# A change to a kernel

A Trainium2 kernel in raw Bass. Each change is traced through the code before it is run; then its result is given, and at the end why.

## The inputs

The reference program's inputs, by name, type and shape:

~~~text
L0_attn_x: float32 [2, 2048, 256]
L0_attn_Wq: float32 [3, 256, 256]
L0_attn_bq: float32 [3, 256]
L0_attn_Wk: float32 [3, 256, 256]
L0_attn_bk: float32 [3, 256]
L0_attn_Wv: float32 [3, 256, 256]
L0_attn_bv: float32 [3, 256]
L0_attn_Wo: float32 [3, 256, 256]
L0_attn_bo: float32 [3, 256]
L0_attn_omega: float32 [3, 16, 8]
L0_attn_ln1_g: float32 [3, 256]
L0_attn_ln1_b: float32 [3, 256]
L0_attn_ln2_g: float32 [3, 256]
L0_attn_ln2_b: float32 [3, 256]
L0_attn_W1: float32 [3, 256, 1024]
L0_attn_bf1: float32 [3, 1024]
L0_attn_W2: float32 [3, 1024, 256]
L0_attn_bf2: float32 [3, 256]
L0_ffn_wqkv: float32 [2, 256, 1536]
L0_ffn_q_scale: float32 [2, 64]
L0_ffn_k_scale: float32 [2, 64]
L0_ffn_wo: float32 [2, 512, 256]
L0_ffn_ln_g: float32 [2, 256]
L0_ffn_ln_b: float32 [2, 256]
L0_ffn_w1: float32 [2, 256, 1364]
L0_ffn_b1: float32 [2, 1364]
L0_ffn_w2: float32 [2, 682, 256]
L0_ffn_b2: float32 [2, 256]
L0_c: float32 [2, 256]
L0_wmod: float32 [256, 1536]
~~~

## The kernel

This version passes the check below. Parts that the changes do not touch are left out, as marked.

~~~python
from contextlib import ExitStack
import numpy as np
import concourse.bass as bass
from concourse import mybir
F = mybir.dt.float32
FR = mybir.dt.float32r
ALU = mybir.AluOpType
ACT = mybir.ActivationFunctionType
AX = mybir.AxisListType
NT, NC, D = 32, 8, 256
NG = 3 * NC
EPS = 1e-5
NEG = -1e30
HID = 682
SUB = 129
# ... lines 16 to 21 left out
def plan():
    o = []
    def weights(l, *names):
        for nm in names:
            o.extend(("wload", l, nm, p) for p in range(PIECE[nm]))
# ... lines 27 to 46 stand in the diff
        on_()
# ... lines 48 to 75 stand in the diff
        if g // NC < 2:
# ... lines 77 to 90 stand in the diff
        def weigh(t):
            j = t // 2
            if t % 2 == 0 and (4 * g + j) % 16:
                o.append(("inter", g, j))
            o.append(("sums", g, t))
# ... lines 96 to 107 stand in the diff
            if t == 5:
                o.append(("atl", g, 0))
            if t % 2 == 0 and (4 * g + t // 2) % 16 != 15:
                o.append(("state", g, t // 2))
            if t == 6:
                o.extend([("wo", g, 0), ("ln1", g, 0)])
            if t == 7:
                o.extend([("ln1n", g, 0), ("ln1g", g, 0)])
            if t in (2, 3, 6, 7):
                o.extend([("rec", g, t // 4, 2 * (t % 2)), ("rec", g, t // 4, 2 * (t % 2) + 1)])
# ... lines 118 to 123 stand in the diff
            o.extend(fill.pop(0))
        o.extend(pieces)
        weigh(7)
    def pieces_of(l, *names):
        return [[("wload", l, nm, p)] for nm in names for p in range(PIECE[nm])]
    o.extend([("consts",), ("cin",), ("pin", 0), ("pst", 0), ("pn", 0), ("mod",)])
    o.extend([("rows", 0)])
    weights(0, "wq", "wk")
# ... lines 132 to 138 stand in the diff
        nxt = g + 1 if g + 1 < NG else None
        ahead, later = [], []
        if l == 0 and c + 2 < NC:
            ahead = [[("pin", c + 2)], [("pst", c + 2)], [("pn", c + 2)], [("pm", c + 2)]]
        if g == 0:
            ahead += pieces_of(0, "w1", "w2")
        if c == NC - 1 and l < 2:
            ahead += pieces_of(l + 1, "wq", "wk", "wv")
            later = pieces_of(l + 1, "wo")
        if c == NC - 1 and l == 2:
            ahead += pieces_of(3, "wqkv")[:3]
# ... lines 150 to 160 stand in the diff
        for p in range(PIECE["wqkv"]):
            if not (l == 0 and p < 3):
                o.append(("wload", 3 + 2 * l, "wqkv", p))
        o.append(("rowsB", l))
# ... lines 165 to 176 left out
def attention(o, l):
    u0 = NT * l
    first, last = u0, u0 + NT - 1
    def has(u):
        return first <= u <= last
# ... lines 182 to 233 stand in the diff
    def turn(c):
        o.extend([("ft", l, c, 0), ("ft", l, c, 1)])
    norm(0)
    turn(0)
# ... lines 238 to 240 left out
        for hb in range(6):
# ... lines 242 to 253 left out
EVENTS = {
    "cin": ["cin"], "mod": ["mod_x", "mod_s", "mod_b", "mod_pe"], "mod2": ["mod2"],
    "rows": ["om"], "pst": ["p_ag", "p_rs"], "pn": ["p_n"], "pm": ["p_m0", "p_m1"],
    "xt": ["xt_pe", "xt_hi", "xt_lo"], "xb": ["xb"], "proj": ["proj_pe", "proj"], "feat": ["feat_pe", "feat"],
    "vp": ["vp_pe", "vp"], "kt": ["kt_pe", "kt"], "scan": ["scan", "qz"], "den": ["den_pe", "den"], "rec": ["rec"],
    "pairs": ["pairs_pe", "mask"], "sums": ["sums_pe"], "att": ["att", "at_hi"], "atl": ["at_lo"],
    "state": ["state_pe", "sbd"], "wo": ["wo_pe", "wo"],
# ... lines 261 to 269 stand in the diff
def events_of(kind, key):
    out = list(EVENTS.get(kind, ()))
    if kind == "fln":
        out = ["fln_ag", "fln_rs"] if len(key) == 1 else ["fs_ag", "fs_rs"]
    if kind == "up":
# ... lines 275 to 284 stand in the diff
def build(nc, ctx, ins, out):
    order = plan()
    count, nth = {}, {}
    staged = [tuple(key) for kind, *key in order if kind == "wload"]
# ... lines 289 to 294 left out
    S = {ev: ctx.enter_context(nc.semaphore("s_" + ev)) for ev in count}
    def on(ev, *key):
        return S[ev], nth[(ev, *key)]
# ... lines 298 to 303 left out
    TH, TL = sb("TH", [128, 2, 2, 4 * SUB], FR), sb("TL", [128, 2, 2, 4 * SUB], FR)
    R = sb("R", [128, 6, 512], FR)
    G = sb("G", [128, 25, 512])
# ... lines 307 to 346 left out
    REC = G[:, 24, :]
# ... lines 348 to 376 left out
    TAKES = {"xt": "xt_lo", "proj": "proj", "feat": "feat", "vp": "vp", "kt": "kt", "pairs": "mask", "den": "den",
             "wo": "wo", "ht": "ht_lo", "up": "relu",
             "bx": "bx_lo", "bq": "bq_a", "bkk": "bk_n", "bv": "bv", "bt": None, "bs": "sm_a", "bw": None,
             "bwo": "bwo",
             "ft": "ft_lo", "fgate": "gelu", "fup": "fgg"}
    ring, former, at = [4, 5, 6, 7], {}, 0
    for kind, *key in order:
        if kind == "phase":
# ... lines 385 to 398 stand in the diff
        return on(*held[(kind, *key)])
    def has_former(kind, *key):
        return held[(kind, *key)] is not None
# ... lines 402 to 442 left out
        for at, n, q, _ in w_src(ph, nm, p):
# ... lines 444 to 467 left out
    def wt(nm, a, n):
        o = REG[nm] + a
        return WH[:, o:o + n], WL[:, o:o + n]
# ... lines 471 to 474 left out
    def pair(ap):
        return ap.rearrange("p (t d) -> p t d", t=2)
# ... lines 477 to 507 left out
        lc, hb = divmod(n, 6)
# ... lines 509 to 513 left out
        if kind in ("pst", "ln1", "ln2", "fln"):
# ... lines 515 to 518 left out
    def walk(todo):
        for kind, *key in order:
            if kind in todo:
                todo[kind](*key)
    def tensor(e):
        def mm(o, l, r, start):
            return e.matmul(o, l, r, start=start, stop=True, skip_group_check=True)
        def mm3(o, l, r, start):
            mm(o, l[0], r[0], start)
            mm(o, l[0], r[1], False)
            return mm(o, l[1], r[0], False)
        def tr(o, i):
            return e.transpose(o, i, IDN)
        def turned(s, k, a, n):
            return TH[:, s, k, a:a + n], TL[:, s, k, a:a + n]
        def bank_free(*step):
            if has_former(*step):
                e.wait_ge(*given_back(*step))
# ... lines 537 to 539 left out
        def mod():
# ... lines 541 to 547 left out
        def xt(g, k):
# ... lines 549 to 558 left out
            i.then_inc(S["xt_pe"], 1)
        def proj(g, i):
            l, nm, m = g // NC, "wq" if i < 2 else "wk", i % 2
            if i == 0:
                e.wait_ge(*on("xt_lo", g, 1))
            if g % NC == 0:
                weights_ready(l, nm)
# ... lines 566 to 572 stand in the diff
            e.wait_ge(*on("proj", g, i))
            if g % NC == 0 and i == 0:
                e.wait_ge(*on("om", l))
            bank_free("feat", g, i)
            mm(P("feat", g, i), OM[:, l % 2, :], QF(i), True)
            mm(P("feat", g, i), HM, SQ(i), False).then_inc(S["feat_pe"], 1)
        def vp(g, i):
            if g % NC == 0:
                weights_ready(g // NC, "wv")
            bank_free("vp", g, i)
# ... lines 583 to 589 stand in the diff
            e.wait_ge(*on("feat", g, 3))
            bank_free("kt", g, i)
            p = P("kt", g, i)
# ... lines 593 to 596 left out
        def pairs(g, t):
            j, cols = t // 2, slice(128 * (t // 2), 128 * (t // 2) + 128)
# ... lines 599 to 608 left out
        def half_free(g, j):
            if j % 2 == 0:
                if g or j:
                    e.wait_ge(*on("att", *half_before(g, j // 2)))
# ... lines 613 to 634 left out
        def state(g, j):
            tile = 4 * g + j
            if j % 2 == 0:
                e.wait_ge(*on("kt", g, j // 2))
# ... lines 639 to 647 left out
        def den(g, i):
# ... lines 649 to 653 left out
        def wo(g, i):
            e.wait_ge(*on("at_lo", g, i))
            if g % NC == 0:
                weights_ready(g // NC, "wo")
            bank_free("wo", g, i)
# ... lines 659 to 665 stand in the diff
            e.wait_ge(*on("ln1g", g, i))
            bank_free("ht", g, i)
            for k in range(2):
                for j in range(2):
                    t = tr(pair(P("ht", g, i))[:, k, 128 * j:128 * j + 128], Z(g, i)[:, D * j + 128 * k:D * j + 128 * k + 128])
            t.then_inc(S["ht_pe"], 1)
        def up(g, hb):
            if hb == 0:
                e.wait_ge(*on("ht_lo", g, 1))
                if g % NC == 0:
# ... lines 676 to 682 stand in the diff
                if g:
                    e.wait_ge(*on("fin", g - 1, 1))
                if g % NC == 0:
# ... lines 686 to 692 left out
        def bx(u):
            l, t = divmod(u, NT)
            if t % 4 == 0:
                if l == 0:
                    e.wait_ge(*on("fm0", 2 * NC + t // 4, 0))
                    e.wait_ge(*on("fm1", 2 * NC + t // 4, 1))
                else:
                    e.wait_ge(*on("fe", 0, t // 4, 1))
            bank_free("bx", u)
            for k in range(2):
                i = tr(P("bx", u)[:, 128 * k:128 * k + 128], X[:, t, 128 * k:128 * k + 128])
            i.then_inc(S["bx_pe"], 1)
# ... lines 705 to 709 left out
        def bq(u):
            l, t = divmod(u, NT)
            e.wait_ge(*on("bx_lo", u))
            if t == 0:
                weights_ready(3 + 2 * l, "wqkv")
            bank_free("bq", u)
            qkv(P("bq", u), u, 0).then_inc(S["bq_pe"], 1)
        def bkk(u):
            bank_free("bkk", u)
            qkv(P("bkk", u), u, 512).then_inc(S["bk_pe"], 1)
        def bv(u):
            bank_free("bv", u)
            qkv(P("bv", u), u, 1024).then_inc(S["bv_pe"], 1)
        def bt(u, i):
            e.wait_ge(*(on("brot", u, i)))
            bank_free("bt", u, i)
            p = P("bt", u, i)
            for hp in range(4):
                t = tr(p[:, 128 * hp:128 * hp + 128], QS(i)[:, 128 * hp:128 * hp + 128])
# ... lines 729 to 736 stand in the diff
                hp = 128 * (2 * n + i)
                for kb in range(0 if u % 16 else 1, 2):
                    for par in range(2):
# ... lines 740 to 743 left out
            t.then_inc(S["bs_pe"], 1)
        def bw(u, q):
            e.wait_ge(*on("bp", u, q))
            bank_free("bw", u, q)
            p = P("bw", u, q)
            for i in range(2):
                for kb in range(0 if u % 16 else 1, 2):
                    a = 256 * i + 128 * kb
                    t = tr(p[:, a:a + 128], PR(q)[:, a:a + 128])
            t.then_inc(S["bw_pe"], 1)
        def bm(u, n):
            if n == 0:
                e.wait_ge(*on("bv", u))
                if u % NT:
                    e.wait_ge(*on("bo_v", u - 1))
# ... lines 759 to 767 left out
            t.then_inc(S["bm_pe"], 1)
        def bwo(u):
            l, t = divmod(u, NT)
            e.wait_ge(*on("bo_v", u))
            if t == 0:
                weights_ready(3 + 2 * l, "woB")
            bank_free("bwo", u)
            r = 2 * (u % 3)
            for i in range(4):
                t = mm3(P("bwo", u)[:, 0:256], (R[:, r, 128 * i:128 * i + 128], R[:, r + 1, 128 * i:128 * i + 128]),
                        wt("woB", 256 * i, 256), i == 0)
            t.then_inc(S["bwo_pe"], 1)
        def ft(l, c, k):
# ... lines 781 to 783 left out
                t = tr(P("ft", l, c, k)[:, 128 * j:128 * j + 128], tile_of(lambda i: ZS(c, i), j)[:, 128 * k:128 * k + 128])
            t.then_inc(S["ft_pe"], 1)
        def fgate(l, c, hb):
# ... lines 787 to 794 left out
        def fup(l, c, hb):
# ... lines 796 to 799 left out
        def fdn(l, c, hb):
            if hb == 0:
                if c >= 2:
                    e.wait_ge(*on("fe", l, c - 2, 1))
# ... lines 804 to 812 left out
        def phase(i):
            if i in (1, 3):
                e.wait_ge(*on("bwo", NT * (i // 2) + NT - 1))
                e.wait_ge(*on("bo_v", NT * (i // 2) + NT - 1))
            elif i == 0:
                e.wait_ge(*on("fin", NG - 1, 1))
                e.wait_ge(*on("sbd", NG - 1, 2))
                e.wait_ge(*on("att", NG - 1, 1))
            else:
                e.wait_ge(*on("fe", 0, NC - 1, 1))
# ... lines 823 to 826 left out
    def scalar(e):
# ... lines 828 to 832 left out
        def mod():
            e.wait_ge(s_c, 32)
            af(CT[:, 4:8], CT[:, 0:4], ACT.Exp, scale=-1.0).then_inc(S["mod_x"], 1)
        def turn_hi(step, key, slot, pe, hi):
# ... lines 837 to 847 stand in the diff
            if g % NC == 0 and i == 0:
                e.wait_ge(*rows_ready(l))
            if i < 2:
# ... lines 851 to 856 left out
            af(SQ(i), p, ACT.Square, bias=col).then_inc(S["proj"], 1)
        def feat(g, i):
# ... lines 859 to 864 left out
            if i < 2:
                af(FQ(m, 0), p, ACT.Exp, bias=BLN)
                af(FQ(m, 1), p, ACT.Exp, bias=BEV)
                af(FQ(m, 2), p, ACT.Exp, bias=BOD).then_inc(S["feat"], 1)
            else:
                af(FK(m), p, ACT.Exp, bias=BLN).then_inc(S["feat"], 1)
        def kt(g, i):
            e.wait_ge(*on("kt_pe", g, i))
            e.wait_ge(*on("feat_pe", g, 3))
            e.copy(QF(i), P("kt", g, i)).then_inc(S["kt"], 1)
        def den(g, i):
            e.wait_ge(*on("den_pe", g, i))
            if g or i:
                e.wait_ge(*on("at_lo", *half_before(g, i)))
# ... lines 879 to 901 stand in the diff
            if u % NT >= 3:
# ... lines 903 to 909 stand in the diff
            e.copy(QS(0), P("bq", u))
# ... lines 911 to 917 stand in the diff
            af(SQB(1), P("bkk", u), ACT.Square).then_inc(S["bk_a"], 1)
        def bl(u):
            s = SM[:, u % 4, :]
            e.wait_ge(*on("bk_s", u))
            own[0] += 1
# ... lines 923 to 941 stand in the diff
            e.wait_ge(*on("sm_v", u, q))
            if u % NT:
                e.wait_ge(*on("bw_pe", u - 1, q))
            for i in range(2):
                h = 4 * n + 2 * i + par
# ... lines 947 to 955 stand in the diff
            if u % 16:
                e.copy(PT(q), P("bw", u, q)).then_inc(S["bw_a"], 1)
            else:
                e.copy(pair(PT(q))[:, :, 128:256], pair(P("bw", u, q))[:, :, 128:256]).then_inc(S["bw_a"], 1)
        def bo(u):
            e.wait_ge(*on("bm_pe", u, 1))
            if u % NT >= 3:
                e.wait_ge(*on("bwo_pe", u - 3))
            e.copy(R[:, 2 * (u % 3), :], PS[:, 7, :]).then_inc(S["bo_a"], 1)
        def ft(l, c, k):
# ... lines 966 to 969 left out
        def fgate(l, c, hb):
# ... lines 971 to 976 left out
            af(GG(n), P("fgate", l, c, hb), ACT.Gelu, bias=BC[:, (l + 1) % 2, 8 + hb:9 + hb]).then_inc(S["gelu"], 1)
        def phase(i):
            if i in (1, 3):
                e.wait_ge(*on("bwo", NT * (i // 2) + NT - 1))
                e.wait_ge(*on("bo_v", NT * (i // 2) + NT - 1))
            elif i == 0:
                e.wait_ge(*on("fm0", NG - 1, 0))
                e.wait_ge(*on("fm1", NG - 1, 1))
# ... lines 985 to 992 stand in the diff
            own[0] += 1
            i.then_inc(own_v, 1)
# ... lines 995 to 997 left out
        def tt(o, a, b, op):
            return e.tensor_tensor(o, a, b, op)
# ... lines 1000 to 1047 left out
        def mod():
# ... lines 1049 to 1086 left out
        def pm(c):
# ... lines 1088 to 1090 left out
            n = mark(tt(pair(PB(1)), pair(PB(1)), bcast(MOD[:, b, D:2 * D], 2), ALU.mult))
            e.wait_ge(own_v, n)
            tt(xpair(c, 1), pair(PB(1)), bcast(MOD[:, b, 0:D], 2), ALU.add).then_inc(S["p_m1"], 1)
        def turn_lo(step, key, slot, hi, lo):
            e.wait_ge(*on(hi, *key))
# ... lines 1096 to 1106 stand in the diff
                e.wait_ge(s_ones, 1)
            if g % NC == 0 and i == 0:
                e.wait_ge(*rows_ready(l))
            e.wait_ge(*on("vp_pe", g, i))
# ... lines 1111 to 1116 left out
        def scan(g, m):
            e.wait_ge(*on("feat", g, 2 + m))
# ... lines 1119 to 1124 left out
        def rec(g, i, q):
            if q == 0:
                e.wait_ge(*on("den", g, i))
# ... lines 1128 to 1137 left out
        def att(g, i):
            e.wait_ge(*on("rec", g, i, 3))
            e.wait_ge(*on("sums_pe", g, 4 * i + 3))
            tt(REC, PS[:, 3, :], REC, ALU.mult).then_inc(S["att"], 1)
# ... lines 1142 to 1148 stand in the diff
            tt(SBD[:, new, :, :], pair(PS[:, 2, 0:256]), bcast(BM, 2), ALU.mult).then_inc(S["sbd"], 1)
        def wo(g, i):
            e.wait_ge(*on("wo_pe", g, i))
            e.wait_ge(*on("xb", g))
            if g >= 2 and i == 0:
                e.wait_ge(*on("zdone", g - 2, 1))
            tt(pair(Z(g, i)), pair(P("wo", g, i)), xpair(g % NC, i), ALU.add).then_inc(S["wo"], 1)
# ... lines 1156 to 1160 left out
        def ln1n(g, i):
            e.wait_ge(*on("ln1_rs", g, i))
            z = ztiles(g)[2 * i:2 * i + 2]
            scaled(z, z, mv("ln1", g, i)).then_inc(S["ln1n"], 1)
        def up(g, hb):
# ... lines 1166 to 1171 left out
            if low_half_on_vector(hb):
                e.wait_ge(*on("rh", g, hb))
                tt(R[:, r + 1, :], HF(n), R[:, r, :].bitcast(F), ALU.subtract).then_inc(S["lo_v"], 1)
        def fin(g, i):
            e.wait_ge(*on("dn_pe", g, 7))
            e.wait_ge(*on("hb2", g))
            tt(Z(g, i), PS[:, i, :], Z(g, i), ALU.add).then_inc(S["fin"], 1)
        def ln2(g):
            e.wait_ge(*on("fin", g, 1))
            stats(ztiles(g), ln_slot("ln2", (g,)), "ln2_ag")
        def ln2n(g):
            e.wait_ge(*on("ln2_rs", g))
            scaled(ztiles(g), ztiles(g), mv("ln2", g)).then_inc(S["ln2n"], 1)
        def fln(*key):
# ... lines 1186 to 1188 left out
                stats([[tile_of(PB, j)] for j in range(4)], ln_slot("fln", key), "fln_ag")
            else:
                l, c = key
                e.wait_ge(*on("bwo", NT * l + 4 * c + 3))
# ... lines 1193 to 1196 left out
        def fn(g):
            c = g % NC
            e.wait_ge(*on("fln_rs", g))
            scaled([[tile_of(PB, j)] for j in range(4)], [[X[:, 4 * c + j, :]] for j in range(4)], mv("fln", g)).then_inc(S["fn"], 1)
        def fm(g, i):
            if i == 0:
                return
            b, c = g % NC // 4, g % NC
            e.wait_ge(*on("fn", g))
# ... lines 1206 to 1212 stand in the diff
               TH[:, 0, :, a + 1:a + 129].bitcast(F), ALU.subtract)
            if u % NT >= 4:
                e.wait_ge(*on("bv_pe", u - 4))
            if u % 16 == 0:
                e.memset(TH[:, 0, 1, a:a + 1].bitcast(F), 0.0)
                e.memset(TL[:, 0, 1, a:a + 1].bitcast(F), 0.0).then_inc(S["bx_lo"], 1)
            else:
                b = SUB * ((u - 1) % 4) + 128
# ... lines 1221 to 1234 stand in the diff
            e.wait_ge(own_v, n)
            ts(s[:, 0:16], s[:, 0:16], 1e-24, None, ALU.max).then_inc(S["bk_s"], 1)
        def bn(u):
            s = SM[:, u % 4, :]
            y, t = s[:, 16:32], s[:, 32:48]
            e.wait_ge(*on("bl", u))
# ... lines 1241 to 1245 left out
            if u % NT:
                e.wait_ge(*on("bt_pe", u - 1, 1))
            e.wait_ge(own_v, n)
# ... lines 1249 to 1262 stand in the diff
            e.wait_ge(*on("bs_pe", u, n))
            for i in range(2):
                o = p[:, 256 * i + a0:256 * i + 256]
# ... lines 1266 to 1274 stand in the diff
            if u % 16:
# ... lines 1276 to 1282 stand in the diff
        def bol(u):
# ... lines 1284 to 1290 stand in the diff
        def fnn(l, c):
            e.wait_ge(*on("fs_rs", l, c))
            if c >= 2:
                e.wait_ge(*on("ft_pe", l, c - 2, 1))
            z = [tile_of(lambda i: ZS(c, i), j) for j in range(4)]
            scaled(shifted(c), [[a[:, 0:128], a[:, 128:256]] for a in z], mv("fln", l, c)).then_inc(S["fnn"], 1)
        def ft(l, c, k):
            turn_lo("ft", (l, c, k), c % 2, "ft_hi", "ft_lo")
        def fup(l, c, hb):
# ... lines 1300 to 1303 left out
            stt(GG(n), P("fup", l, c, hb), BC[:, (l + 1) % 2, hb:hb + 1], GG(n), ALU.add, ALU.mult).then_inc(S["fgg"], 1)
# ... lines 1305 to 1308 left out
            if low_half_on_vector(hb):
                e.wait_ge(*on("frh", l, c, hb))
                tt(R[:, r + 1, :], GG(n), R[:, r, :].bitcast(F), ALU.subtract).then_inc(S["flo_v"], 1)
        def fe(l, c, i):
            e.wait_ge(*on("fdn_pe", l, c, 5))
            e.wait_ge(*on("fxb", l, c))
            tt(xpair(c, i), pair(PS[:, 2 * (c % 2) + i, :]), xpair(c, i), ALU.add).then_inc(S["fe"], 1)
        def phase(i):
            if i in (1, 3):
                e.wait_ge(*on("bwo", NT * (i // 2) + NT - 1))
                e.wait_ge(*on("bwo_pe", NT * (i // 2) + NT - 1))
            elif i == 0:
                e.wait_ge(*on("fm0", NG - 1, 0))
                e.wait_ge(*on("fm1", NG - 1, 1))
                e.wait_ge(s_const[3], 16)
                e.wait_ge(s_xp, 16 * 2 * NC)
            else:
                e.wait_ge(*on("fe", 0, NC - 1, 1))
# ... lines 1327 to 1334 stand in the diff
        def mark(i):
            own[0] += 1
            i.then_inc(own_p, 1)
            return own[0]
        def tt(o, a, b, op):
            return e.tensor_tensor(o, a, b, op)
# ... lines 1341 to 1348 left out
        def rowsB(l):
# ... lines 1350 to 1352 left out
            else:
                e.wait_ge(*on("relu", NG - 1, 7))
# ... lines 1355 to 1363 left out
        def rsqrt(kind, key, ag, rs, tiles=4):
# ... lines 1365 to 1375 left out
        def pm(c):
# ... lines 1377 to 1381 left out
            tt(xpair(c, 0), pair(PB(0)), bcast(MOD[:, b, 0:D], 2), ALU.add).then_inc(S["p_m0"], 1)
        def xb(g):
            l = g // NC
            e.wait_ge(*on("xt_pe", g, 1))
# ... lines 1386 to 1389 left out
            t.then_inc(S["xb"], 1)
# ... lines 1391 to 1399 left out
        def ln1g(g, i):
            L = g // NC % 2
            e.wait_ge(*on("ln1n", g, i))
            gain(pair(Z(g, i)), BB[:, L, 2, :], BB[:, L, 3, :]).then_inc(S["ln1g"], 1)
        def hb2(g):
# ... lines 1405 to 1407 left out
            t.then_inc(S["hb2"], 1)
        def up(g, hb):
# ... lines 1410 to 1414 left out
            tt(R[:, r + 1, :], HF(n), R[:, r, :].bitcast(F), ALU.subtract).then_inc(S["lo_p"], 1)
        def ln2(g):
            rsqrt("ln2", (g,), "ln2_ag", "ln2_rs")
        def ln2g(g, i):
            L = g // NC % 2
            q = pair(Z(g, i))
            e.wait_ge(*on("ln2n", g))
# ... lines 1422 to 1424 left out
        def fx(g, i):
            L, b = g // NC % 2, g % NC // 4
            q, o = pair(Z(g, i)), pair(PB(i))
            e.wait_ge(*on("ln2n", g))
# ... lines 1429 to 1435 left out
        def fln(*key):
# ... lines 1437 to 1440 left out
        def fm(g, i):
# ... lines 1442 to 1444 left out
            e.wait_ge(*on("fn", g))
            gain(xpair(c, 0), MOD[:, b, 4 * D:5 * D], MOD[:, b, 3 * D:4 * D]).then_inc(S["fm0"], 1)
        def btab(u):
# ... lines 1448 to 1451 left out
            tt(t, t, QSB[:, u // NT, :], ALU.mult).then_inc(S["tab"], 1)
        def brot(u, i):
            q, o, T0 = heads(QS(i)), heads(T2(i)), 128 * i
            e.wait_ge(*(on("bk_n", u) if i else on("bq_a", u)))
            e.wait_ge(*on("tab", u))
            tt(o[:, :, 0:32], q[:, :, 32:64], bcast(TB[:, u % 3, T0 + 64:T0 + 96], 8), ALU.mult)
            n = mark(tt(o[:, :, 32:64], q[:, :, 0:32], bcast(TB[:, u % 3, T0 + 96:T0 + 128], 8), ALU.mult))
            e.wait_ge(*(on("bk_v", u) if i else on("bq_v", u)))
            e.wait_ge(own_p, n)
            tt(QS(i), SQB(i), T2(i), ALU.add).then_inc(S["brot"], 1)
        def bp(u, q):
            s, h, a0 = SM[:, u % 4, :], 4 * (q // 2) + q % 2, 0 if u % 16 else 128
            p = pair(PR(q))[:, :, a0:256]
            e.wait_ge(*on("rden", u, q))
            tt(p, p, s[:, 56 + h:59 + h:2].unsqueeze(2).broadcast_to([128, 2, 256 - a0]), ALU.mult).then_inc(S["bp"], 1)
        def fg(l, c, i):
# ... lines 1468 to 1470 left out
            e.wait_ge(*on("fnn", l, c))
            gain(pair(ZS(c, i)), BB[:, L, 0, :], BB[:, L, 1, :]).then_inc(S["fg"], 1)
        def fxb(l, c):
            e.wait_ge(*on("fnn", l, c))
# ... lines 1475 to 1477 left out
        def fup(l, c, hb):
# ... lines 1479 to 1483 left out
            tt(R[:, r + 1, :], GG(n), R[:, r, :].bitcast(F), ALU.subtract).then_inc(S["flo_p"], 1)
        def fo(l, c, i):
            b, q, o = c // 4, xpair(c, i), pair(XO(c, i))
            e.wait_ge(*on("fe", l, c, i))
# ... lines 1488 to 1491 left out
        def phase(i):
            if i in (1, 3):
                e.wait_ge(*on("bwo", NT * (i // 2) + NT - 1))
            elif i == 0:
                e.wait_ge(*on("fm0", NG - 1, 0))
                e.wait_ge(*on("fm1", NG - 1, 1))
                e.wait_ge(s_xp, 16 * 2 * NC)
            else:
                e.wait_ge(*on("fe", 0, NC - 1, 1))
# ... lines 1501 to 1503 left out
    def sync(e):
# ... lines 1505 to 1520 left out
        def pin(c):
# ... lines 1522 to 1524 left out
            for i in range(2):
                e.dma_start(pair(PB(i)), x_d[4 * c + 2 * i:4 * c + 2 * i + 2].rearrange("t p d -> p t d")).then_inc(s_xin, 16)
        def rows(l):
# ... lines 1528 to 1533 left out
            for i, nb in enumerate(("bv", "bo", "ln1_g", "ln1_b", "ln2_g", "ln2_b", "bf2")):
                e.dma_start(BB[:, l % 2, i, :], ins["L0_attn_" + nb][l:l + 1, :].broadcast_to([128, D])).then_inc(s, 16)
# ... lines 1536 to 1542 left out
        def rowsB(l):
            s, L = s_rowsB[l], (l + 1) % 2
            e.wait_ge(s_bz, l + 1)
            e.wait_ge(*(on("zdone", NG - 1, 1) if l else on("zdone", 2 * NC - 1, 1)))
            if l == 0:
                e.wait_ge(*on("sums_pe", NG - 1, 7))
                e.wait_ge(*on("state_pe", NG - 1, 2))
# ... lines 1550 to 1553 left out
            for i, nm in enumerate(("ln_g", "ln_b", "b2")):
                e.dma_start(BB[:, L, i, :], ins["L0_ffn_" + nm][l:l + 1, :].broadcast_to([128, D])).then_inc(s, 16)
# ... lines 1556 to 1573 left out
        def xl(g):
# ... lines 1575 to 1578 left out
            else:
                e.wait_ge(s_xp, 32 * c)
                e.wait_ge(*on("fn", g - 1))
            for i in range(2):
                e.dma_start(pair(PB(i)), x_d[4 * c + 2 * i:4 * c + 2 * i + 2].rearrange("t p d -> p t d")).then_inc(s_xin, 16)
# ... lines 1584 to 1588 left out
        def btab(u):
# ... lines 1590 to 1595 left out
        def bwo(u):
            l, t = divmod(u, NT)
            b, r = divmod(t, 16)
            e.wait_ge(*on("bwo", u))
            e.dma_start(xs_d[l][b, 1 + 128 * r:129 + 128 * r, :], X[:, t, 128:256]).then_inc(s_xs[t // 4], 16)
# ... lines 1601 to 1621 left out
        def phase(i):
# ... lines 1623 to 1641 left out
    def _(e):
        tensor(e)
    @block.scalar
    def _(e):
        scalar(e)
    @block.vector
    def _(e):
        vector(e)
    @block.gpsimd
    def _(e):
        gpsimd(e)
    @block.sync
    def _(e):
# ... lines 1655 to 1665 left out
    before = np.where(i[None, :] >= i[:, None], 0.0, NEG).astype(f)
# ... lines 1667 to 1696 left out
~~~

## The check

Each version is built for the chip and then run in the instruction-level simulator with its race detector on. The run must end, and the outputs must be finite and agree with the reference within bounds. A version can fail by a data race, a semaphore race, a deadlock, NaN or inf, wrong values, a read of memory that it has not written, or a refusal by the build. The simulator fills memory that was never written with NaN and refuses most reads of bytes that still belong to an earlier tile. The race detector takes semaphore waits and drains, with what follows from them, as order. Queue order serves between TensorE's matmuls and transposes, except in the row-tile case below; on another engine it does not order a compute instruction's write after an earlier compute instruction's read, whatever the distance. It also counts as data races, when nothing orders them, two engines on one PSUM bank and 32-partition quadrant, reads included; two matmuls from different row tiles of one tiling mode into one bank and quadrant; and two Pool instructions in which different Q7 cores both read or both write the same 16 partitions, the cores being counted from each operand's start partition. A wait on an engine's compute instruction covers its earlier compute instructions. Most reads of SBUF or PSUM bytes last written under another tensor's name are refused, padding included.

## Change 1, to the kernel above

~~~diff
--- before.py
+++ after.py
@@ -27,20 +27,17 @@
     def prologue(c):
         o.extend([("pin", c), ("pst", c), ("pn", c), ("pm", c)])
     def front(g):
-        return [[("proj", g, 0)], [("proj", g, 1)], [("feat", g, 0)], [("proj", g, 2)], [("feat", g, 1), ("proj", g, 3)],
+        return [[("proj", g, 0)], [("proj", g, 1)], [("feat", g, 0)], [("proj", g, 2)], [("feat", g, 1)], [("proj", g, 3)],
                 [("feat", g, 2), ("vp", g, 0), ("scan", g, 0)], [("feat", g, 3), ("vp", g, 1), ("scan", g, 1)]]
     def tail(g, last, nxt, fill):
         fill = list(fill)
         ahead = front(nxt) if nxt is not None else []
-        def on_(n=1):
-            for _ in range(n):
-                if ahead:
-                    o.extend(ahead.pop(0))
+        def on_():
+            if ahead:
+                o.extend(ahead.pop(0))
         def more():
             if fill:
                 o.extend(fill.pop(0))
-        if nxt is not None:
-            o.append(("xb", nxt))
         on_()
         if g is not None:
             o.append(("atl", g, 1))
@@ -48,28 +45,25 @@
         if g is not None:
             o.extend([("wo", g, 1), ("ln1", g, 1)])
         on_()
+        if g is not None:
+            o.extend([("ln1n", g, 1), ("ln1g", g, 1)])
         if last is not None:
             o.extend([("fin", last, 0), ("fin", last, 1)])
-        if g is not None:
-            o.extend([("ln1n", g, 1), ("ln1g", g, 1)])
         on_()
         more()
+        on_()
+        on_()
         if last is not None:
             o.append(("ln2", last))
-        on_()
-        if last is not None:
-            o.append(("ln2n", last))
-        on_()
         more()
         on_()
         if g is not None:
             o.extend([("ht", g, 0), ("ht", g, 1)])
+        on_()
+        if last is not None:
+            o.append(("ln2n", last))
         if nxt is not None:
             o.extend([("kt", nxt, 0), ("kt", nxt, 1)])
-        if g is not None:
-            o.append(("hb2", g))
-        if last is not None:
-            second_norm(last)
         while fill:
             more()
     def second_norm(g):
@@ -77,14 +71,14 @@
             o.extend([("ln2g", g, 0), ("ln2g", g, 1)])
         else:
             o.extend([("xl", g), ("fx", g, 0), ("fx", g, 1), ("xst", g), ("fln", g), ("fn", g), ("fm", g, 0), ("fm", g, 1)])
-    def units(g, ffn, nxt, fill):
+    def units(g, ffn, last, nxt, fill):
         fill = list(fill)
         pieces = []
         if ffn is not None:
-            pieces = [("up", ffn, 0), ("up", ffn, 1)]
-            for hb in range(2, 8):
-                pieces += [("dn", ffn, hb - 2), ("up", ffn, hb)]
-            pieces += [("dn", ffn, 6), ("dn", ffn, 7)]
+            pieces = [("up", ffn, 0), ("up", ffn, 1), ("up", ffn, 2)]
+            for hb in range(3, 8):
+                pieces += [("dn", ffn, hb - 3), ("up", ffn, hb)]
+            pieces += [("dn", ffn, 5), ("dn", ffn, 6), ("dn", ffn, 7)]
         def piece():
             if pieces:
                 o.append(pieces.pop(0))
@@ -96,12 +90,16 @@
             if t % 4 == 3:
                 o.append(("att", g, t // 4))
         if g is None:
+            if last is not None:
+                second_norm(last)
+            if ffn is not None:
+                o.append(("hb2", ffn))
             o.extend(pieces)
             return
         for t in range(8):
             o.append(("pairs", g, t))
             if t == 7 and nxt is not None:
-                o.extend([("xt", nxt, 0), ("xt", nxt, 1)])
+                o.extend([("xt", nxt, 0), ("xt", nxt, 1), ("xb", nxt)])
             piece()
             if t in (1, 5):
                 o.append(("den", g, t // 4))
@@ -118,6 +116,10 @@
             piece()
             if t:
                 weigh(t - 1)
+            if t == 2 and last is not None:
+                second_norm(last)
+            if t == 5 and ffn is not None:
+                o.append(("hb2", ffn))
             if t % 2 and fill:
                 o.extend(fill.pop(0))
         while fill:
@@ -132,7 +134,7 @@
     o.extend([("pm", 0), ("mod2",), ("pin", 1), ("pst", 1), ("pn", 1), ("pm", 1)])
     weights(0, "wv")
     o.append(("rows", 1))
-    o.extend([("xt", 0, 0), ("xt", 0, 1)])
+    o.extend([("xt", 0, 0), ("xt", 0, 1), ("xb", 0)])
     tail(None, None, 0, [pieces_of(0, "wo")[0]])
     for g in range(NG):
         l, c = divmod(g, NC)
@@ -150,11 +152,11 @@
         if g and c == 0:
             w = pieces_of(l, "w1", "w2")
             later = [sum(w[:4], []), sum(w[4:], [])]
-        if c == 0 and l == 1:
+        if c == 1 and l == 1:
             later += [[("rows", 2)]]
-        units(g, g - 1 if g else None, nxt, ahead)
+        units(g, g - 1 if g else None, g - 2 if g > 1 else None, nxt, ahead)
         tail(g, g - 1 if g else None, nxt, later)
-    units(None, NG - 1, None, [])
+    units(None, NG - 1, NG - 2, None, [])
     o.extend([("fin", NG - 1, 0), ("fin", NG - 1, 1), ("ln2", NG - 1), ("ln2n", NG - 1)])
     second_norm(NG - 1)
     for l in range(2):
@@ -182,52 +184,73 @@
     def put(u, *step):
         if has(u):
             o.append((step[0], u) + step[1:])
-    put(first, "bx")
-    put(first + 1, "bx")
-    put(first + 2, "bx")
-    for u in (first, first + 1):
-        put(u, "btab")
-        put(u, "bq")
-        put(u, "brot", 0)
-        put(u, "bkk")
-        put(u, "bl")
-        put(u, "bn")
-        put(u, "brot", 1)
-        put(u, "bv")
-        put(u, "bt", 0)
-        if u == first:
-            put(u, "bt", 1)
-    for u in range(first, last + 3):
+    def turn(u):
+        put(u, "bx")
+        put(u, "bxa")
+        put(u, "bxl")
+    def project(u):
+        for step in ("btab", "bq", "bqa", "bqv", ("brot", 0), "bkk", "bka", "bkv", "bl", "bn", ("brot", 1), "bv", "bva",
+                     ("bt", 0), "bqt"):
+            put(u, *(step if isinstance(step, tuple) else (step,)))
+    for u in range(first, first + 3):
+        turn(u)
+    project(first)
+    put(first, "bt", 1)
+    put(first, "bkt")
+    project(first + 1)
+    for u in range(first, last + 2):
         put(u, "bs", 0)
-        put(u, "sm", 0)
-        put(u, "sm", 1)
         put(u + 1, "bt", 1)
+        put(u + 2, "bq")
+        put(u - 1, "bw", 2)
+        put(u - 1, "bw", 3)
+        put(u, "bs", 1)
+        put(u + 2, "bkk")
+        put(u - 1, "bm", 1)
+        put(u + 2, "bv")
+        put(u + 3, "bx")
+        put(u, "bw", 0)
+        put(u, "bw", 1)
+        put(u - 1, "bwo")
+        put(u + 2, "bt", 0)
+        put(u, "bm", 0)
+        put(u + 1, "bkt")
+        put(u, "se", 0)
+        put(u - 1, "bwa", 3)
+        put(u + 2, "bqa")
+        put(u, "se", 1)
+        put(u - 1, "bo")
+        put(u + 2, "bka")
+        put(u, "se", 2)
+        put(u + 2, "bl")
+        put(u + 2, "bva")
+        put(u, "bwa", 1)
+        put(u, "se", 3)
+        put(u + 3, "bxa")
+        put(u, "sx", 0)
+        put(u, "sx", 1)
+        put(u - 1, "bwv", 2)
+        put(u, "rp", 0)
+        put(u, "sx", 2)
+        put(u + 2, "bqv")
+        put(u, "rp", 1)
+        put(u, "sx", 3)
+        put(u - 1, "bol")
+        put(u + 2, "bkv")
+        put(u, "bwv", 0)
+        put(u + 2, "bn")
+        put(u, "rp", 2)
+        put(u + 2, "bqt")
+        put(u - 1, "bwx")
+        put(u + 3, "bxl")
+        put(u, "rp", 3)
         put(u + 2, "btab")
-        put(u + 2, "bq")
         put(u, "bp", 0)
-        put(u - 1, "bw", 2)
-        put(u, "bs", 1)
-        put(u, "sm", 2)
+        put(u + 2, "brot", 0)
         put(u, "bp", 1)
-        put(u + 2, "brot", 0)
-        put(u + 2, "bkk")
-        put(u + 2, "bl")
-        put(u - 1, "bw", 3)
-        put(u, "sm", 3)
-        put(u - 1, "bm", 1)
-        put(u + 2, "bn")
-        put(u + 2, "bv")
-        put(u - 1, "bo")
-        put(u + 3, "bx")
         put(u, "bp", 2)
         put(u + 2, "brot", 1)
-        put(u, "bw", 0)
-        put(u - 1, "bol")
-        put(u, "bw", 1)
-        put(u + 2, "bt", 0)
         put(u, "bp", 3)
-        put(u, "bm", 0)
-        put(u - 1, "bwo")
 def hidden(o, l):
     def norm(c):
         o.extend([("fs", l, c), ("fln", l, c), ("fnn", l, c), ("fg", l, c, 0), ("fg", l, c, 1), ("fxb", l, c)])
@@ -261,9 +284,11 @@
     "ln1": ["ln1_ag", "ln1_rs"], "ln1n": ["ln1n"], "ln1g": ["ln1g"], "ht": ["ht_pe", "ht_hi", "ht_lo"], "hb2": ["hb2"],
     "up": ["up_pe", "relu", "rh"], "dn": ["dn_pe"], "fin": ["fin"], "ln2": ["ln2_ag", "ln2_rs"], "ln2n": ["ln2n"],
     "ln2g": ["zdone"], "fx": ["zdone"], "fln": ["fln_ag", "fln_rs"], "fn": ["fn"],
-    "bx": ["bx_pe", "bx_hi", "bx_lo"], "btab": ["tab"], "bq": ["bq_pe", "bq_a", "bq_v"],
-    "bkk": ["bk_pe", "bk_a", "bk_s"], "bl": ["bl"], "bn": ["bk_n", "bk_v"], "brot": ["brot"], "bv": ["bv_pe", "bv"], "bs": ["bs_pe"], "sm": ["sm_v", "sm_a"],
-    "bp": ["rden", "bp"], "bm": ["bm_pe"], "bo": ["bo_a"], "bol": ["bo_v"], "bwo": ["bwo_pe", "bwo"],
+    "bx": ["bx_pe"], "bxa": ["bx_hi"], "bxl": ["bx_lo"], "btab": ["tab"], "bq": ["bq_pe"],
+    "bqa": ["bq_a"], "bqv": ["bq_v"], "brot": ["brot"], "bkk": ["bk_pe"], "bka": ["bk_a"], "bkv": ["bk_s"], "bl": ["bl"],
+    "bn": ["bk_n", "bk_v"], "bv": ["bv_pe"], "bva": ["bv"], "bt": ["bt_pe"], "bqt": ["bt_q"], "bkt": ["bt_k"],
+    "bs": ["bs_pe"], "sx": ["sm_v"], "se": ["sm_a"], "rp": ["rden"], "bp": ["bp"], "bw": ["bw_pe"], "bwa": ["bw_a"],
+    "bwv": ["bw_v"], "bm": ["bm_pe"], "bo": ["bo_a"], "bol": ["bo_v"], "bwo": ["bwo_pe"], "bwx": ["bwo"],
     "fg": ["fg"], "fxb": ["fxb"], "fnn": ["fnn"], "ft": ["ft_pe", "ft_hi", "ft_lo"],
     "fgate": ["fgate_pe", "gelu"], "fup": ["fup_pe", "fgg", "frh"], "fdn": ["fdn_pe"], "fe": ["fe"], "fo": ["fo"],
 }
@@ -275,10 +300,6 @@
         out.append("lo_v" if low_half_on_vector(key[1]) else "lo_p")
     if kind == "fup":
         out.append("flo_v" if low_half_on_vector(key[2]) else "flo_p")
-    if kind == "bt":
-        out = ["bt_pe", "bt_k" if key[1] else "bt_q"]
-    if kind == "bw":
-        out = ["bw_pe", "bw_a" if key[1] % 2 else "bw_v"]
     if kind == "fm":
         out.append("fm1" if key[1] else "fm0")
     return out
@@ -385,14 +406,14 @@
             ring, at = ([4, 5, 6, 7], 0) if key[0] in (1, 3) else ([0, 1, 2, 3, 4, 5, 6], 0)
         if kind not in TAKES:
             continue
-        taken = TAKES[kind] or events_of(kind, key)[1]
+        taken = TAKES[kind] or ("bt_" + "qk"[key[1]] if kind == "bt" else "bw_" + "va"[key[1] % 2])
         for q in ((0, 1) if kind in ("pairs", "bs") else (None,)):
             b = ring[at % len(ring)]
             at += 1
             place = (kind, *key) if q is None else (kind, *key, q)
             bank[place] = b
             held[place] = former.get(b)
-            former[b] = (taken, key[0], 2 * key[1] + q) if kind == "bs" else (taken, *key)
+            former[b] = (taken, key[0], 2 * key[1] + q) if kind == "bs" else (taken, key[0]) if kind == "bt" else (taken, *key)
     def P(kind, *key):
         return PS[:, bank[(kind, *key)], :]
     def given_back(kind, *key):
@@ -566,7 +587,7 @@
             bank_free("proj", g, i)
             for k in range(2):
                 t = mm3(P("proj", g, i), [a[:, 256 * k + 128 * m:256 * k + 128 * m + 128] for a in wt(nm, 0, 512)],
-                        turned(0, k, 0, 512), k == 0)
+                        turned(g % 2, k, 0, 512), k == 0)
             t.then_inc(S["proj_pe"], 1)
         def feat(g, i):
             l = g // NC
@@ -583,7 +604,7 @@
             p = P("vp", g, i)
             for j in range(2):
                 for k in range(2):
-                    t = mm3(p[:, D * j:D * j + D], turned(0, k, 128 * (2 * i + j), 128),
+                    t = mm3(p[:, D * j:D * j + D], turned(g % 2, k, 128 * (2 * i + j), 128),
                             [a[:, 256 * k:256 * k + 256] for a in wt("wv", 0, 512)], j == 0 and k == 0)
             t.then_inc(S["vp_pe"], 1)
         def kt(g, i):
@@ -659,7 +680,7 @@
             p = P("wo", g, i)
             for j in range(2):
                 for k in range(2):
-                    t = mm3(p[:, D * j:D * j + D], turned(1, k, 128 * (2 * i + j), 128),
+                    t = mm3(p[:, D * j:D * j + D], turned(g % 2, k, 128 * (2 * i + j), 128),
                             [a[:, 256 * k:256 * k + 256] for a in wt("wo", 0, 512)], j == 0 and k == 0)
             t.then_inc(S["wo_pe"], 1)
         def ht(g, i):
@@ -676,7 +697,7 @@
                     weights_ready(g // NC, "w1")
             bank_free("up", g, hb)
             for k in range(2):
-                t = mm3(P("up", g, hb), wt("w1", 1024 * k + 128 * hb, 128), turned(0, k, 0, 512), k == 0)
+                t = mm3(P("up", g, hb), wt("w1", 1024 * k + 128 * hb, 128), turned(g % 2, k, 0, 512), k == 0)
             t.then_inc(S["up_pe"], 1)
         def dn(g, hb):
             if hb == 0:
@@ -729,8 +750,8 @@
             t.then_inc(S["bt_pe"], 1)
         def bs(u, n):
             if n == 0:
-                e.wait_ge(*on("bt_q", u, 0))
-                e.wait_ge(*on("bt_k", u, 1))
+                e.wait_ge(*on("bt_q", u))
+                e.wait_ge(*on("bt_k", u))
             for par in range(2):
                 bank_free("bs", u, n, par)
             for i in range(2):
@@ -837,11 +858,9 @@
             return e.copy(TH[:, slot, key[-1], 0:512], P(step, *key)).then_inc(S[hi], 1)
         def xt(g, k):
             e.wait_ge(*on("xt_pe", g, k))
-            if g and k == 0:
-                e.wait_ge(*on("vp_pe", g - 1, 1))
-                if g > 1:
-                    e.wait_ge(*on("up_pe", g - 2, 7))
-            turn_hi("xt", (g, k), 0, "xt_pe", "xt_hi")
+            if g > 1 and k == 0:
+                e.wait_ge(*on("up_pe", g - 2, 7))
+            turn_hi("xt", (g, k), g % 2, "xt_pe", "xt_hi")
         def proj(g, i):
             l = g // NC
             e.wait_ge(*on("proj_pe", g, i))
@@ -879,23 +898,20 @@
             af(REC, P("den", g, i), ACT.Identity, bias=BEPS).then_inc(S["den"], 1)
         def att(g, i):
             e.wait_ge(*on("att", g, i))
-            if g:
-                e.wait_ge(*on("wo_pe", g - 1, i))
-            e.copy(TH[:, 1, :, 256 * i:256 * i + 256], pair(REC)).then_inc(S["at_hi"], 1)
+            if i == 0:
+                e.wait_ge(*on("vp_pe", g, 1))
+            e.copy(TH[:, g % 2, :, 256 * i:256 * i + 256], pair(REC)).then_inc(S["at_hi"], 1)
         def ht(g, i):
             e.wait_ge(*on("ht_pe", g, i))
-            if i == 0:
-                if g:
-                    e.wait_ge(*on("up_pe", g - 1, 7))
-                e.wait_ge(*on("vp_pe", min(g + 1, NG - 1), 1))
-            e.copy(TH[:, 0, :, 256 * i:256 * i + 256], pair(P("ht", g, i))).then_inc(S["ht_hi"], 1)
+            e.wait_ge(*on("wo_pe", g, 1))
+            e.copy(TH[:, g % 2, :, 256 * i:256 * i + 256], pair(P("ht", g, i))).then_inc(S["ht_hi"], 1)
         def up(g, hb):
             n = n_hb(g, hb)
             e.wait_ge(*on("up_pe", g, hb))
             if n >= 2:
                 e.wait_ge(*lo_event(*hb_at(n - 2)))
             af(HF(n), P("up", g, hb), ACT.Relu, bias=BC[:, g // NC % 2, 4 + hb:5 + hb]).then_inc(S["relu"], 1)
-        def bx(u):
+        def bxa(u):
             e.wait_ge(*on("bx_pe", u))
             if u % NT >= 4:
                 e.wait_ge(*on("bv_pe", u - 4))
@@ -903,7 +919,7 @@
                 e.wait_ge(*on("bx_lo", u - 3))
             a = 1 + SUB * (u % 4)
             e.copy(TH[:, 0, :, a:a + 128], P("bx", u)[:, 0:256].rearrange("p (k n) -> p k n", k=2)).then_inc(S["bx_hi"], 1)
-        def bq(u):
+        def bqa(u):
             e.wait_ge(*on("bq_pe", u))
             if u % NT:
                 e.wait_ge(*on("bt_pe", u - 1, 0))
@@ -911,7 +927,7 @@
             if u % NT:
                 e.wait_ge(*on("brot", u - 1, 0))
             af(SQB(0), P("bq", u), ACT.Square).then_inc(S["bq_a"], 1)
-        def bkk(u):
+        def bka(u):
             e.wait_ge(*on("bk_pe", u))
             if u % NT:
                 e.wait_ge(*on("brot", u - 1, 1))
@@ -923,19 +939,17 @@
             af(s[:, 16:32], s[:, 0:16], ACT.Ln).then_inc(own_a, 1)
             e.wait_ge(own_a, own[0])
             af(s[:, 16:32], s[:, 16:32], ACT.Exp, scale=-0.5).then_inc(S["bl"], 1)
-        def bv(u):
+        def bva(u):
             e.wait_ge(*on("bv_pe", u))
             if u % NT >= 3:
                 e.wait_ge(*on("bm_pe", u - 3, 1))
             e.copy(VB(u), P("bv", u)).then_inc(S["bv"], 1)
-        def bt(u, i):
-            if i == 0:
-                return
+        def bkt(u):
             e.wait_ge(*on("bt_pe", u, 1))
             if u % NT >= 2:
                 e.wait_ge(*on("bs_pe", u - 2, 1))
             e.copy(KT(u), P("bt", u, 1)).then_inc(S["bt_k"], 1)
-        def sm(u, q):
+        def se(u, q):
             n, par = divmod(q, 2)
             a0 = 0 if u % 16 else 128
             s, p = SM[:, u % 4, :], P("bs", u, n, par)
@@ -947,9 +961,7 @@
                 t = af(PR(q)[:, 256 * i + a0:256 * i + 256], p[:, 256 * i + a0:256 * i + 256], ACT.Exp,
                        bias=s[:, 40 + h:41 + h], scale=s[:, 16 + h:17 + h], acc=s[:, 48 + h:49 + h])
             t.then_inc(S["sm_a"], 1)
-        def bw(u, q):
-            if q % 2 == 0:
-                return
+        def bwa(u, q):
             e.wait_ge(*on("bw_pe", u, q))
             if u % NT:
                 e.wait_ge(*on("bm_pe", u - 1, q // 2))
@@ -985,8 +997,10 @@
                 e.wait_ge(s_xp, 16 * 2 * NC)
             else:
                 e.wait_ge(*on("fe", 0, NC - 1, 1))
-        walk({"mod": mod, "xt": xt, "proj": proj, "feat": feat, "kt": kt, "den": den, "att": att, "ht": ht, "up": up, "bx": bx, "bq": bq,
-              "bkk": bkk, "bl": bl, "bv": bv, "bt": bt, "sm": sm, "bw": bw, "bo": bo, "ft": ft, "fgate": fgate, "phase": phase})
+            if i in (0, 2):
+                e.preload_act_table_set("natural_log_exp_and_others")
+        walk({"mod": mod, "xt": xt, "proj": proj, "feat": feat, "kt": kt, "den": den, "att": att, "ht": ht, "up": up, "bxa": bxa,
+              "bqa": bqa, "bka": bka, "bl": bl, "bva": bva, "bkt": bkt, "se": se, "bwa": bwa, "bo": bo, "ft": ft, "fgate": fgate, "phase": phase})
     def vector(e):
         own = [0]
         def mark(i):
@@ -1096,11 +1110,11 @@
             k = key[-1]
             tt(TL[:, slot, k, 0:512], P(step, *key), TH[:, slot, k, 0:512].bitcast(F), ALU.subtract).then_inc(S[lo], 1)
         def xt(g, k):
-            turn_lo("xt", (g, k), 0, "xt_hi", "xt_lo")
+            turn_lo("xt", (g, k), g % 2, "xt_hi", "xt_lo")
         def ht(g, i):
             e.wait_ge(*on("ht_hi", g, i))
             cols = slice(256 * i, 256 * i + 256)
-            tt(TL[:, 0, :, cols], pair(P("ht", g, i)), TH[:, 0, :, cols].bitcast(F), ALU.subtract).then_inc(S["ht_lo"], 1)
+            tt(TL[:, g % 2, :, cols], pair(P("ht", g, i)), TH[:, g % 2, :, cols].bitcast(F), ALU.subtract).then_inc(S["ht_lo"], 1)
         def vp(g, i):
             l = g // NC
             if g == 0 and i == 0:
@@ -1142,7 +1156,7 @@
         def atl(g, i):
             e.wait_ge(*on("at_hi", g, i))
             cols = slice(256 * i, 256 * i + 256)
-            tt(TL[:, 1, :, cols], pair(REC), TH[:, 1, :, cols].bitcast(F), ALU.subtract).then_inc(S["at_lo"], 1)
+            tt(TL[:, g % 2, :, cols], pair(REC), TH[:, g % 2, :, cols].bitcast(F), ALU.subtract).then_inc(S["at_lo"], 1)
         def state(g, j):
             new = (4 * g + j + 1) % 2
             e.wait_ge(*on("state_pe", g, j))
@@ -1206,7 +1220,7 @@
             n = mark(tt(xpair(c, i), xpair(c, i), bcast(MOD[:, b, 4 * D:5 * D], 2), ALU.mult))
             e.wait_ge(own_v, n)
             tt(xpair(c, i), xpair(c, i), bcast(MOD[:, b, 3 * D:4 * D], 2), ALU.add).then_inc(S["fm1"], 1)
-        def bx(u):
+        def bxl(u):
             a = SUB * (u % 4)
             e.wait_ge(*on("bx_hi", u))
             tt(TL[:, 0, :, a + 1:a + 129], P("bx", u)[:, 0:256].rearrange("p (k n) -> p k n", k=2),
@@ -1221,14 +1235,14 @@
                 e.wait_ge(*on("bx_lo", u - 1))
                 e.tensor_copy(TH[:, 0, 1, a:a + 1], TH[:, 0, 1, b:b + 1].bitcast(F))
                 e.tensor_copy(TL[:, 0, 1, a:a + 1], TL[:, 0, 1, b:b + 1].bitcast(F)).then_inc(S["bx_lo"], 1)
-        def bq(u):
+        def bqv(u):
             s = SM[:, u % 4, :]
             e.wait_ge(*on("bq_a", u))
             n = mark(e.tensor_reduce(s[:, 0:8], heads(SQB(0)), AX.X, ALU.add))
             e.wait_ge(*on("tab", u))
             e.wait_ge(own_v, n)
             tt(heads(SQB(0)), heads(QS(0)), bcast(TB[:, u % 3, 0:64], 8), ALU.mult).then_inc(S["bq_v"], 1)
-        def bkk(u):
+        def bkv(u):
             s = SM[:, u % 4, :]
             e.wait_ge(*on("bk_a", u))
             n = mark(e.tensor_reduce(s[:, 8:16], heads(SQB(1)), AX.X, ALU.add))
@@ -1249,14 +1263,12 @@
             tt(heads(QS(1)), heads(P("bkk", u)), inner(s[:, 24:32], 64), ALU.mult).then_inc(S["bk_n"], 1)
             e.wait_ge(*on("bk_n", u))
             tt(heads(SQB(1)), heads(QS(1)), bcast(TB[:, u % 3, 128:192], 8), ALU.mult).then_inc(S["bk_v"], 1)
-        def bt(u, i):
-            if i:
-                return
+        def bqt(u):
             e.wait_ge(*on("bt_pe", u, 0))
             if u % NT >= 2:
                 e.wait_ge(*on("bs_pe", u - 2, 1))
             e.tensor_copy(QT(u), P("bt", u, 0)).then_inc(S["bt_q"], 1)
-        def sm(u, q):
+        def sx(u, q):
             n, par = divmod(q, 2)
             a0, h = 0 if u % 16 else 128, 4 * n + par
             s, p = SM[:, u % 4, :], P("bs", u, n, par)
@@ -1266,9 +1278,7 @@
                 k = mark(e.tensor_tensor_reduce(o, o, MSK[:, a0:256], 1.0, NEG, ALU.add, ALU.max, s[:, 32 + h + 2 * i:33 + h + 2 * i]))
             e.wait_ge(own_v, k)
             stt(s[:, 40 + h:43 + h:2], s[:, 32 + h:35 + h:2], -1.0, s[:, 16 + h:19 + h:2], ALU.mult, ALU.mult).then_inc(S["sm_v"], 1)
-        def bw(u, q):
-            if q % 2:
-                return
+        def bwv(u, q):
             e.wait_ge(*on("bw_pe", u, q))
             if u % NT:
                 e.wait_ge(*on("bm_pe", u - 1, q // 2))
@@ -1276,7 +1286,7 @@
                 e.tensor_copy(PT(q), P("bw", u, q)).then_inc(S["bw_v"], 1)
             else:
                 e.tensor_copy(pair(PT(q))[:, :, 128:256], pair(P("bw", u, q))[:, :, 128:256]).then_inc(S["bw_v"], 1)
-        def bp(u, q):
+        def rp(u, q):
             s, h = SM[:, u % 4, :], 4 * (q // 2) + q % 2
             e.wait_ge(*on("sm_a", u, q))
             e.reciprocal(s[:, 56 + h:59 + h:2], s[:, 48 + h:51 + h:2]).then_inc(S["rden"], 1)
@@ -1284,7 +1294,7 @@
             r = 2 * (u % 3)
             e.wait_ge(*on("bo_a", u))
             tt(R[:, r + 1, :], PS[:, 7, :], R[:, r, :].bitcast(F), ALU.subtract).then_inc(S["bo_v"], 1)
-        def bwo(u):
+        def bwx(u):
             t = u % NT
             e.wait_ge(*on("bwo_pe", u))
             tt(X[:, t, :], P("bwo", u)[:, 0:256], X[:, t, :], ALU.add).then_inc(S["bwo"], 1)
@@ -1327,8 +1337,8 @@
                 e.wait_ge(*on("fdn_pe", 0, NC - 1, 5))
         walk({"consts": consts, "wload": wload, "mod": mod, "mod2": mod2, "pst": pst, "pn": pn, "pm": pm, "xt": xt,
               "ht": ht, "vp": vp, "scan": scan, "rec": rec, "pairs": pairs, "att": att, "atl": atl, "state": state, "wo": wo, "ln1": ln1, "ln1n": ln1n, "up": up,
-              "fin": fin, "ln2": ln2, "ln2n": ln2n, "fln": fln, "fn": fn, "fm": fm, "bx": bx, "bq": bq, "bkk": bkk, "bn": bn,
-              "bt": bt, "sm": sm, "bw": bw, "bp": bp, "bol": bol, "bwo": bwo, "fnn": fnn, "ft": ft, "fup": fup, "fe": fe,
+              "fin": fin, "ln2": ln2, "ln2n": ln2n, "fln": fln, "fn": fn, "fm": fm, "bxl": bxl, "bqv": bqv, "bkv": bkv, "bn": bn,
+              "bqt": bqt, "sx": sx, "bwv": bwv, "rp": rp, "bol": bol, "bwx": bwx, "fnn": fnn, "ft": ft, "fup": fup, "fe": fe,
               "phase": phase})
     def gpsimd(e):
         own = [0]
~~~

### Trace

1. Hunks in diff order.
   - `front`/`tail`: 8 front entries instead of 7; `xb`, `hb2`, `second_norm` and `ln2n` move.
   - `units`: gains `last`; three `up` before the first `dn`; takes `second_norm` at t=2, `hb2` at t=5 and `xb` at t=7.
   - Top level: `rows(2)` moves from c=0 to c=1.
   - `attention`: bx, bq, bkk, bv, bt, bw, bwo and sm are split per engine and reordered.
   - `EVENTS`, `events_of`, the bank `taken` rule: renamed to match.
   - TH/TL slot becomes `g % 2` for xt, att, ht and their readers; scalar waits change.
   - Scalar `phase` gains `preload_act_table_set`; the `walk` tables of scalar and vector are renamed. The `walk` tables of tensor, gpsimd and sync are not touched.

2. Front count. `tail` now calls `on_()` at: start, the kept line after `atl`, after `ln1`, after `fin`, twice after `more()`, after the second `more()`, and after `ht`. That is 8, and `front` has 8 entries, the last with `vp 1`. `kt` follows the eighth, so `feat 3` is earlier. Closed.

3. TH/TL slots. For g=5 slot 1 is written by xt(5), read by proj and vp, written by att(5), read by wo, written by ht(5), read by up(5), and written next by xt(7).
   - att: `if i == 0: e.wait_ge(*on("vp_pe", g, 1))` covers proj and vp, which are earlier on TensorE.
   - ht: `e.wait_ge(*on("wo_pe", g, 1))` covers wo 0 and 1.
   - xt(7): `e.wait_ge(*on("up_pe", g - 2, 7))` waits up(5,7).
   - TL is written by Vector behind `at_hi`, `ht_hi` and `xt_hi`, so it inherits these waits. All readers use `turned(g % 2, ...)`.
   
   Is up(5,7) issued before xt(7) in units(6)? The 16 pieces put `up 7` at index 12, and with two pieces a trip 14 are issued before t=7. Closed.

4. Moved `second_norm`. units(g) at t=2 emits second_norm(g-2). wo(g,0) at t=6 waits `on("zdone", g - 2, 1)`, which is earlier. second_norm(7) falls in units(9), and `rows(2)` in tail(9), so the overwriting of `BB[:, 0]` is asked for after its last use. hb2(7) is in units(8). Closed, except that the waits inside `rows` are left out.

5. Three `up` before `dn 0`. R has six rows, three hi/lo pairs. up(3) comes after dn(0), and up(g+1,0) after dn(g,5). HF waits `lo_event(*hb_at(n - 2))`, fed by earlier items. The row index in `up` is in left-out lines; the printed shape fits three pairs.

6. Attention, bank ring [0..6]. TensorE takes 15 banks a trip: bs(u,0) x2, bt(u+1,1), bq(u+2), bw(u-1,2), bw(u-1,3), bs(u,1) x2, bkk, bv, bx(u+3), bw(u,0), bw(u,1), bwo(u-1), bt(u+2,0). Each waits for the take seven earlier.
   - bs(u,1) waits sm_a(u,0) and bt_q(u+1).
   - bkk(u+2) waits sm_a(u,1), and bv(u+2) waits bt_k(u+1).
   - bx(u+3) waits bq_a(u+2).
   - bwo(u-1) waits sm_a(u,2), and bt(u+2,0) waits sm_a(u,3).
   
   Scalar emits bkt, se0, bwa(u-1,3), bqa, se1, bo, bka, se2, bl, bva, bwa(u,1), se3. No wait of these needs a TensorE step behind the take that waits for it. The banks close among TensorE, Scalar, Vector and Pool.

7. TensorE items now come first in a trip, ahead of items that feed them. So program order must be checked on every engine that walks the same key, sync included. Sync has two handlers here, `btab(u)` and `bwo(u)`, and sync walks the keys in plan order. The latter reads:
   `e.wait_ge(*on("bwo", u))`
   `e.dma_start(xs_d[l][b, ...], X[:, t, 128:256])`
   The event `bwo` now belongs to item `bwx`: `"bwo": ["bwo_pe"], "bwx": ["bwo"]`. It is incremented only by Vector's `bwx`.
   
   Before the change, a trip held `btab(u+2)` near its start and `bwo(u-1)` last. Sync therefore issued the table load first and the wait afterwards.

8. After the change, the trip holds `put(u - 1, "bwo")` in the TensorE part and `put(u + 2, "btab")` close to the end. Sync runs bwo(u-1) and then btab(u+2). Can Vector reach bwx(u-1) without btab(u+2)? Vector's order is sx0, sx1, bwv(u-1,2), rp0, sx2, bqv(u+2), rp1, sx3, bol, bkv, bwv(u,0), bn, rp2, bqt, bwx(u-1). Vector `bqv` holds
   `e.wait_ge(*on("tab", u))`
   and `tab` is incremented by Pool's `btab`, `tt(t, t, QSB[:, u // NT, :], ALU.mult).then_inc(S["tab"], 1)`. This multiplies a TB tile in place, so that tile needs fresh table data for each u.

9. By hand.
   - Prologue: project(0) and project(1) load tables 0 and 1, with no bwo ahead.
   - u=0: bwo(-1) is dropped by `has`; btab(2) is issued, so tab reaches 3.
   - u=1: sync meets bwo(0) and waits for bwo count 1. Vector in this trip comes to bqv(3) and waits for tab count 4. Pool is at btab(3), needing the load that sync's btab(3) makes. Sync's btab(3) stands behind bwo(0). bwx(0), which would give bwo count 1, stands behind bqv(3) on Vector.
   
   The cycle is sync bwo(0), Vector bwx(0), Vector bqv(3), Pool btab(3), sync btab(3), sync bwo(0). No engine in it can move.

10. Could something break the cycle? TB has three slots indexed `u % 3`; slot 0 for u=3 must be reloaded after tile 0, so prologue loads cannot serve. The bodies of sync's `btab` and Pool's wait for it are left out; a load ahead of its own key would escape. But the printed `bwo` waits unconditionally, and the diff moves no sync handler. The dead stop follows if sync's `btab(u)` loads the table of u.

11. Remaining places. QS(0) is rewritten by bqa(u+2) behind bt_pe(u+1,0) and SQB behind brot(u+1,0). VB is behind bm_pe(u-1,1). Those waits are kept. `preload_act_table_set` names a set that holds exp and ln; the Trainium skill's ScalarE page lists it so. Whether the builder has that method is not printed.

12. Weighing. The group phase, with its riskiest write att into TH slot `g % 2`, is closed by `vp_pe`. In the attention phase the order of `bwo` and `btab` on sync closes a cycle at u=1, on every schedule, since each queue waits in its own order. The forecast is a deadlock in the first attention layer, with the left-out body of sync's `btab` as the doubt.

Verdict before the run: it deadlocks (chance of passing: 19 in 100).

### Result

The version deadlocked.

~~~text
DeadlockException: Deadlock detected!
simulate(): machine quiescent with 9 timeline(s) still parked — deadlock:
  Core 0: PL waits for SP, SP waits for DVE, DVE waits for PL.
  Core 0: PL is stuck at I-38225 (TensorTensor, kernel.py:1350): s_tab_in0 (Sem231) is 16 and must be >= 32. SP I-40490 (DMACopy, kernel.py:1605) would add 16, but comes 2 instructions after I-40487, where SP is stuck; 20 more instructions would add to it.
  Core 0: SP is stuck at I-40487 (DMACopy, kernel.py:1610): s_bwo (Sem197) is 0 and must be >= 1. DVE I-31296 (TensorTensor, kernel.py:1013) would add 1, but comes 22 instructions after I-31261, where DVE is stuck; 63 more instructions would add to it.
  Core 0: DVE is stuck at I-31261 (EventSemaphore, just before kernel.py:1013): s_tab (Sem169) is 3 and must be >= 4. PL I-38225 (TensorTensor, kernel.py:1350) would add 1, but PL is stuck at it; 60 more instructions would add to it.
  Core 0: PE is stuck at I-11257 (EventSemaphore, just before kernel.py:552): s_bp (Sem193) is 4 and must be >= 5. PL I-38227 (TensorTensor, kernel.py:1350) would add 1, but comes 1 instruction after I-38225, where PL is stuck; 251 more instructions would add to it.
  Core 0: ACT is stuck at I-23470 (Activation, kernel.py:852): s_bk_s (Sem176) is 3 and must be >= 4. DVE I-31275 (TensorScalarPtr, kernel.py:1011) would add 1, but com
~~~

## Trying a fix

Steps 8 and 9 found it: SP at `s_bwo` (0, needs 1), DVE at `s_tab` (3, needs 4), PL at `s_tab_in0` (16, needs 32). Sync must meet `btab(u+2)` before `bwo(u-1)`; moving it before `bq` leaves Pool's order unchanged. The ACT line is cut.

~~~diff
--- before.py
+++ after.py
@@ -202,4 +202,5 @@
         put(u, "bs", 0)
         put(u + 1, "bt", 1)
+        put(u + 2, "btab")
         put(u + 2, "bq")
         put(u - 1, "bw", 2)
@@ -245,5 +246,4 @@
         put(u + 3, "bxl")
         put(u, "rp", 3)
-        put(u + 2, "btab")
         put(u, "bp", 0)
         put(u + 2, "brot", 0)
~~~

Sync issues table u+2 before it waits for `bwx(u-1)`, and the next table's load stands behind a `bwx` that Vector reaches a trip earlier than the `bqv` needing it. Pool still runs `btab(u+2)` before `bp(u,0)`. The slot's previous tile, u-1, was last used by `brot(u-1,1)`, three trips back. The remaining risk is a race in the reordered attention steps or in the left-out waits, which the early stop hid. Chance of passing: 77 in 100.

The patched version passed the check.

The run confirms that putting `btab` ahead of `bwo` in a trip breaks the cycle and that the check finds no race behind it; the patched version was not run on a chip. The patch cures the fault and adds no wait. It moves one line of the new order and gives up only the late place of `btab`. That the slot is free by then rests partly on left-out waits of the two `btab` bodies.

## Why change 1 failed

The rule that decides comes from the message and the code: each engine stops at an unmet wait and does not reach the instructions behind it until the wait is met. A load that the awaited engine needs, directly or through another engine, before it can make the awaited increment must therefore not stand behind that wait.

Before the change each trip emitted `btab` ahead of `bwo`, which kept sync's load in front of its wait.

A chip would hang too (not run): the Trainium skill's page on debugging hangs lists an unsatisfiable set of semaphore waits as a cause.

The trace in hindsight. The forecast of a deadlock was right. Steps 7 to 9 decided it: the changed order of `bwo` and `btab` on sync, then the trip u=1 by hand. The message shows the same three engines in the cycle, and the pass of the patched version bears the cause out.

Step 1's list of split items leaves out `bp`, whose reciprocal became `rp`, and step 6's list for Scalar leaves out `bxa(u+3)`, its last item in a trip; the outcome turned on neither.

Steps 7, 8 and 10 rested on left-out lines: sync's walk, the definition of Pool's `t`, and the bodies of `btab`. Pool's wait on `s_tab_in0`, which sync's later load would raise, settles step 10's doubt. The build got through, which settles step 11's doubt about `preload_act_table_set`.

To carry over. When one plan list orders several engines and an item is split or moved, write out the new order for every engine that still walks the old key, DMA queues included. Check that no wait now stands ahead of an instruction that the awaited engine needs, directly or through another engine, before it can make the awaited increment.
